# A change to a kernel

A Trainium2 kernel in raw Bass. Each change is traced through the code before it is run; then its result is given, and at the end why.

## The inputs

The reference program's inputs, by name, type and shape:

~~~text
x: float32 [64, 64, 512]
itok_B_0_7: int32 [64]
L0_cond_Wg: float32 [512, 2048]
L0_cond_Wu: float32 [512, 2048]
L0_cond_Wd: float32 [2048, 512]
L0_cond_Ag: float32 [8, 512, 16]
L0_cond_Bg: float32 [8, 16, 2048]
L0_cond_Au: float32 [8, 512, 16]
L0_cond_Bu: float32 [8, 16, 2048]
L0_cond_Ad: float32 [8, 2048, 16]
L0_cond_Bd: float32 [8, 16, 512]
L1_cond_weights: float32 [8, 64, 64]
~~~

## The kernel

This version passes the check below. Parts that the changes do not touch are left out, as marked.

~~~python
from contextlib import ExitStack
import concourse.bass as bass
from concourse import mybir
F32 = mybir.dt.float32
F32R = mybir.dt.float32r
I32 = mybir.dt.int32
ALU = mybir.AluOpType
ACT = mybir.ActivationFunctionType
P = 128
BATCH, SEQ, D, I = 64, 64, 512, 2048
ADAPTERS, RANK = 8, 16
CH = I // P
KT = D // P
GROUPS, GT, HALF = 4, 1024, 512
STEPS = GROUPS * CH
SLOTS = GT // SEQ
QUADS, QS = 4, 4
QT, QR = QS * SEQ, QS * RANK
LATE_T = 5
BLK = 2 * HALF
WB = 2 * P
PIECE = 2
PIECES = CH // PIECE
BC = 2 * WB
GATHER = SLOTS * 16
PAIRS, KC = 16, CH // 2
PPG = PAIRS // GROUPS
HD = D // 2
TR = 2 * RANK
WHI, AHI, WLO, ALO = 0, HD, HD + TR, 2 * HD + TR
WIDE, SLIM = 2 * HD + 2 * TR, 2 * HD
# ... lines 32 to 38 stand in the diff
WD_ORDER = (WDT1, WD11, WDT2, WDN4, WD21, WDT3, WD22)
AD_SLOTS = (WD11, WDT1, WDN4, WD21)
AD_SLOT_AFTER = ((4, 5, 6, 6), (1, 2, 4, 5))
KIB4 = 4096
def cond_resid_kernel(nc, x, xg, idx, packed, wd, a_gu, b_gu, a_d, b_d, w1, slot_mask, tok_mask, eye, out):
    ctx = ExitStack()
    with ctx:
        def sem(name):
            return ctx.enter_context(nc.semaphore(name))
        slab = ctx.enter_context(nc.sbuf_tensor("slab", [P, 53208], F32))
        base = nc.sbuf_base - 53208 * 4
        def at(name, offset, shape, dt=F32):
            return nc.alloc_sbuf_tensor_at(name, shape, dt, offset=base + offset)
        xst = [at(f"xst{k}", k * KIB4, [P, BLK]) for k in range(8)]
        xo_hi = [at(f"xo_hi{k}", 32768 + k * 8192, [P, BLK], F32R) for k in range(7)]
        xo_lo = [at(f"xo_lo{k}", 32768 + k * 8192 + KIB4, [P, BLK], F32R) for k in range(7)]
        raw = [at(f"raw{i}", 90112 + i * KIB4, [P, 4 * WB]) for i in range(2)]
        wsum = at("wsum", 98304, [P, 4 * WB])
        w_hi = [at(f"w_hi{i}", 102400 + i * 14336, [P, 7 * WB], F32R) for i in range(2)]
        w_lo = [at(f"w_lo{i}", 102400 + i * 14336 + 7168, [P, 7 * WB], F32R) for i in range(2)]
        p1_s = at("p1_s", 131072, [P, HALF])
        p5_s = at("p5_s", 133120, [P, HALF])
        u2_s = at("u2_s", 135168, [P, HALF])
        v22 = at("v22", 137216, [P, HALF])
# ... lines 63 to 69 stand in the diff
        t_f = at("t_f", 202752, [P, QT])
        b_raw = at("b_raw", 188416, [P, PIECE, WB])
        b_hl = at("b_hl", 190464, [P, PIECE, BC], F32R)
        hs1, hs2, hs3 = [at(f"hs{i + 1}", 204800 + i * 2048, [P, HALF]) for i in range(3)]
# ... lines 74 to 78 left out
        smask = at("smask", 211200, [P, QS])
# ... lines 80 to 105 left out
        ps = [ctx.enter_context(nc.psum_tensor(f"ps{i}", [P, 2 * D], F32)) for i in range(4)]
        RA = [ps[0][:, 0:D], ps[2][:, 0:D]]
        RB = [ps[0][:, D:2 * D], ps[2][:, D:2 * D]]
        RC = [ps[1][:, 0:D], ps[3][:, 0:D]]
        RD = ps[3][:, D:2 * D]
        RT = ps[1][:, D:2 * D]
        T_BANKS = [RT, RA[1], RB[1], RC[1]]
        h_dram = nc.dram_tensor("h_dram", (PAIRS, PRODUCTS, P, KC, P), F32, kind="Internal").ap()
        wd_dram = nc.dram_tensor("wd_dram", (2, P, KC, HD), F32, kind="Internal").ap()
# ... lines 115 to 121 stand in the diff
        bq0_hi_done, bq0_lo_done = sem("bq0_hi_done"), sem("bq0_lo_done")
        bq_in = [sem(f"bq_in{i}") for i in range(4)]
# ... lines 124 to 134 stand in the diff
        p1_kept, p5_kept, u2_kept = sem("p1_kept"), sem("p5_kept"), sem("u2_kept")
        c11_done, u3_done, v22_done, c12_done = sem("c11_done"), sem("u3_done"), sem("v22_done"), sem("c12_done")
        silu1_done, silu2_done = sem("silu1_done"), sem("silu2_done")
        h1_done, h2_done = sem("h1_done"), sem("h2_done")
# ... lines 139 to 177 left out
        def x_turn(g, k):
            return 7 * g + X_ORDER[g].index(XOPS[k])
        def piece_of(g, k):
            return PIECES - 1 - k if g % 2 else k
        def chunk_of(s):
            g, c = divmod(s, CH)
# ... lines 184 to 186 left out
        def load_no(s):
            return s - PIECE * (s // CH)
        block = ctx.enter_context(nc.Block())
        @block.sync
# ... lines 191 to 199 stand in the diff
                for k in range(4):
                    sp.dma_start(xst[k][:, :], xg[g, :, k]).then_inc(x_in[k], 16)
            def store_op(s, op, tile, col):
                g, k = s // CH, chunk_of(s) // 2
                sp.dma_start(h_dram[PPG * g:PPG * (g + 1), op, :, k, :].rearrange("q p t -> p q t"),
                             tile[:, col:col + HALF].rearrange("p (q t) -> p q t", q=PPG)).then_inc(h_stored[op], 16)
            def store_even(s):
                sp.wait_ge(h1_done, s + 1)
                store_op(s, H11, h_f[0], 0)
            def store_odd(s):
                sp.wait_ge(h2_done, s + 1)
                store_op(s, H22, h_f[1], HALF)
                sp.wait_ge(h1_done, s + 1)
# ... lines 213 to 234 left out
            def load_wd11():
                sp.wait_ge(x_lo_done, 7 * GROUPS)
                load_parts(WD11, WLO, wd[0])
            def load_wd12():
                sp.wait_ge(x_lo_done, 7 * GROUPS)
                sp.wait_ge(t_lo_done, 2 * QUADS * GROUPS)
# ... lines 241 to 245 left out
            def load_wd21_early():
                sp.wait_ge(x_lo_done, 7 * GROUPS)
# ... lines 248 to 370 left out
                sp.wait_ge(y_done[j], p + 1)
                sp.dma_start(out[p, :, j], xs[p % 3][:, j, :]).then_inc(y_last_stored, 16)
            sp.wait_ge(y_last_stored, 32)
        @block.gpsimd
# ... lines 375 to 385 stand in the diff
                pool.dma_start(b_raw[:, :, :], b_gu[(i + 1) % PIECES].rearrange("a r k c -> (a r) k c")).then_inc(b_in, 16)
            def b_lo(i):
                pool.wait_ge(b_hi_done, i + 1)
                pool.tensor_tensor(b_hl[:, :, WB:2 * WB], b_raw[:, :, :], b_hl[:, :, 0:WB].bitcast(F32), ALU.subtract)\
                    .then_inc(b_lo_done, 1)
            def store_b(i):
# ... lines 392 to 402 stand in the diff
                               tile[:, col:col + HALF].rearrange("p (q t) -> p q t", q=PPG)).then_inc(h_stored[op], 16)
            def store_s3(n):
                pool.wait_ge(hs3_done, n + 1)
# ... lines 406 to 446 left out
            def load_mix(p):
# ... lines 448 to 452 left out
                for b in range(QS):
                    a = number(pool, seq_of(p, b))
                    r = SEQ * (b % 2)
                    for part, tile in enumerate((mix_hi, mix_lo)):
                        pool.dma_start(tile[p % 2][r:r + SEQ, b // 2, r:r + SEQ].bitcast(F32),
                                       w1_dram[part, bass.ds(a, 1)].rearrange("a c d -> (a c) d")).then_inc(mix_in[p % 2], 16)
            def store_y(p):
                for j in range(2):
# ... lines 461 to 478 stand in the diff
                if s < PIECES:
                    b_lo(s)
                    store_b(s)
# ... lines 482 to 488 stand in the diff
                    store_tables()
                if s % 2:
# ... lines 491 to 508 left out
        @block.scalar
        def _(act):
# ... lines 511 to 517 stand in the diff
            def hi(dst, src):
                return act.activation(dst, src, ACT.Copy)
            def x_hi(g, k):
# ... lines 521 to 530 stand in the diff
                hi(xo_hi[k][:, :], xst[src][:, :]).then_inc(x_hi_done, 1)
            def w_hi_raw(s):
                act.wait_ge(w_in[s % 2], 16 * (load_no(s) // 2 + 1))
# ... lines 534 to 543 stand in the diff
                    act.wait_ge(b_stored, 16 * i)
                hi(b_hl[:, :, 0:WB], b_raw[:, :, :]).then_inc(b_hi_done, 1)
            def bq0_hi(pair):
                q = slice(2 * pair, 2 * pair + 2)
                act.wait_ge(bq_raw_in[pair], 16 * SLOTS // 2)
                hi(bq[0][:, q, :, 0:WB], bq_raw[:, q, :, :]).then_inc(bq0_hi_done, 1)
            def t_hi(g, q):
                i = g * QUADS + q
                act.wait_ge(t_masked, i + 1)
                if g == 1 and q == 0:
                    act.wait_ge(b_stored, 16 * PIECES)
                if g == GROUPS - 1 and q == 0:
                    act.wait_ge(tab_stored, 16 * 5)
                cols = slice(q * QT, (q + 1) * QT)
                hi(t_st[0][g % 2][0:QR, cols], t_f[0:QR, :]).then_inc(t_hi_done, 1)
# ... lines 559 to 576 stand in the diff
                act.activation(p1_s[:, :], p1_s[:, :], ACT.Silu).then_inc(silu1_done, 1)
            def silu_2(s):
                act.wait_ge(c12_done, s + 1)
                act.activation(u2_s[:, :], u2_s[:, :], ACT.Silu).then_inc(silu2_done, 1)
            def table_hi():
                act.wait_ge(tab_in, 32)
                hi(tab_bd_hi[:, :], tab_bd[:, :]).then_inc(tab_hi_done, 1)
                hi(tab_w1_hi[:, :], tab_w1[:, :]).then_inc(tab_hi_done, 1)
            def wd_hi(op):
# ... lines 586 to 589 left out
                elif op == WDT2:
                    act.wait_ge(t2_done, 4)
                    act.wait_ge(p5_done, STEPS)
# ... lines 593 to 599 left out
            def h_hi(n):
# ... lines 601 to 607 left out
                hi(hh[n % 3][:, :, :], h_raw[n % 4][:, :, :]).then_inc(h_hi_done, 1)
            def ad_hi(p, part):
                op = AD_SLOTS[part]
                if part == 0:
                    act.wait_ge(ad_in, 16 * QS * (p + 1))
                if p == 0:
                    act.wait_ge(wd_hi_done, WD_ORDER.index(op) + 1)
# ... lines 615 to 620 left out
                for w in wd_hl[op]:
                    n = w.shape[1]
                    if op == WDN4:
                        src = ad_diff[:, k:k + n, :].rearrange("p k (s r) -> p k s r", s=2)
                    else:
                        src = ad_raw[:, 2 * j:2 * j + 2, e, k:k + n, :].rearrange("p s k r -> p k s r")
# ... lines 627 to 629 left out
            def td_hi(p, j):
# ... lines 631 to 633 left out
                src = td_m[:, j, :].rearrange("p (s r) -> p s r", s=2)
                hi(td_hl[:, j, :, 0, :], src)
                hi(td_hl[:, j, :, 2, :], src).then_inc(td_hi_done[j], 1)
            def td_turn(p, j):
# ... lines 638 to 642 left out
                ra, rb, rc, rd = banks(p)
                hi(td_t[0:3 * TR, j, :], (rb, rd)[j][0:3 * TR, 3 * P:4 * P]).then_inc(td_t_done[j], 1)
# ... lines 645 to 651 stand in the diff
            def x1_split_hi(p, j):
                if j == 0:
# ... lines 654 to 660 left out
                if p == 0:
                    act.wait_ge(wd_lo_done, WD_ORDER.index(WDT2) + 1)
                hi(x1_hi[:, j, :], xs[p % 3][:, j, :]).then_inc(x1_hi_done[j], 1)
# ... lines 664 to 691 stand in the diff
            hi(eye_r[:, :], eye_f[:, :])
            for s in range(1, STEPS - 1):
                g, c = divmod(s, CH)
                first, last = c == 0 and g > 0, c == CH - 1 and g + 1 < GROUPS
# ... lines 696 to 698 left out
                if more:
                    w_hi_raw(s + 1)
# ... lines 701 to 716 left out
                late = LATE_T if g == 0 else 0
# ... lines 718 to 778 left out
        def _(dve):
            def lo(dst, src, hi):
                return dve.tensor_tensor(dst, src, hi.bitcast(F32), ALU.subtract)
            def x_add(g, k, half):
                dst, a, b, op = ((T3, B22, B12, ALU.subtract), (T1, B12, B11, ALU.subtract),
                                 (T2, B22, T1, ALU.subtract), (NT4, B21, T2, ALU.subtract))[k]
                for src in (a, b):
                    if src < 4:
                        dve.wait_ge(x_in[src], 16 * (g + 1))
                    else:
                        dve.wait_ge(x_added[src], g + 1)
                cols = slice(0, BLK) if half is None else slice(half * HALF, (half + 1) * HALF)
                m = dve.tensor_tensor(xst[dst][:, cols], xst[a][:, cols], xst[b][:, cols], op)
                if half != 0:
                    m.then_inc(x_added[dst], 1)
            def x_lo(g, k):
                dve.wait_ge(x_hi_done, x_turn(g, k) + 1)
                lo(xo_lo[k][:, :], xst[XOPS[k]][:, :], xo_hi[k][:, :]).then_inc(x_lo_done, 1)
            def w_add(s, k):
                r = raw[s % 2]
                c = [r[:, i * WB:(i + 1) * WB] for i in range(4)]
                w = [wsum[:, i * WB:(i + 1) * WB] for i in range(4)]
# ... lines 801 to 820 stand in the diff
                lo(w_lo[s % 2][:, b:b + 2 * WB], wsum[:, a:a + 2 * WB], w_hi[s % 2][:, b:b + 2 * WB])\
                    .then_inc(w_lo_done, 1)
            def t_mask(g, q):
                i = g * QUADS + q
                dve.wait_ge(t_done, i + 1)
                if i:
                    dve.wait_ge(t_lo_done, 2 * i)
                bank = T_BANKS[q] if g == 0 else RT
                dve.tensor_tensor(t_f[:, :].rearrange("p (b t) -> p b t", t=SEQ),
                                  bank[:, 0:QT].rearrange("p (b t) -> p b t", t=SEQ),
                                  smask[:, :].unsqueeze(2).to_broadcast([P, QS, SEQ]), ALU.mult).then_inc(t_masked, 1)
            def t_lo(g, q):
                i = g * QUADS + q
                cols = slice(q * QT, (q + 1) * QT)
                gate, up = t_st[0][g % 2], t_st[1][g % 2]
                dve.wait_ge(t_hi_done, 2 * i + 1)
                lo(gate[QR:P, cols], t_f[0:QR, :], gate[0:QR, cols]).then_inc(t_lo_done, 1)
                dve.wait_ge(t_hi_done, 2 * i + 2)
# ... lines 839 to 859 stand in the diff
                    dve.wait_ge(bq0_lo_done, 2)
                elif s % 2:
# ... lines 862 to 867 left out
                dve.wait_ge(v22_done, s + 1)
                dve.tensor_tensor(h_f[s % 2][:, HALF:GT], u2_s[:, :], v22[:, :], ALU.mult).then_inc(h2_done, 1)
            def make_h1(s):
# ... lines 871 to 875 left out
                dve.tensor_tensor(h_f[s % 2][:, 0:HALF], RA[s % 2], p1_s[:, :], ALU.mult).then_inc(h1_done, 1)
            def make_s3(n):
                dve.wait_ge(h1_done, 2 * n + 1)
                dve.wait_ge(h2_done, 2 * n + 1)
                if n:
                    dve.wait_ge(h_stored[HS3], 16 * n)
                dve.tensor_tensor(hs3[:, :], h_f[0][:, 0:HALF], h_f[0][:, HALF:GT], ALU.subtract).then_inc(hs3_done, 1)
            def make_s1(n):
                dve.wait_ge(h2_done, 2 * n + 2)
                if n:
                    dve.wait_ge(h_stored[HS1], 16 * n)
                dve.tensor_tensor(hs1[:, :], h_f[0][:, HALF:GT], h_f[1][:, HALF:GT], ALU.add).then_inc(hs1_done, 1)
            def make_s2(n):
# ... lines 889 to 891 left out
                dve.tensor_tensor(hs2[:, :], hs1[:, :], h_f[0][:, 0:HALF], ALU.subtract).then_inc(hs2_done, 1)
            def make_s4(n):
                dve.wait_ge(hs2_done, n + 1)
                dve.wait_ge(h1_done, 2 * n + 2)
                dve.wait_ge(h_stored[HS2], 16 * (n + 1))
                dve.tensor_tensor(hs2[:, :], h_f[1][:, 0:HALF], hs2[:, :], ALU.subtract).then_inc(hs4_done, 1)
            def table_lo():
                dve.wait_ge(tab_hi_done, 2)
                dve.tensor_tensor(tab_bd[:, :], tab_bd[:, :], tab_bd_hi[:, :].bitcast(F32), ALU.subtract).then_inc(tab_lo_done, 1)
                dve.tensor_tensor(tab_w1[:, :], tab_w1[:, :], tab_w1_hi[:, :].bitcast(F32), ALU.subtract).then_inc(tab_lo_done, 1)
# ... lines 902 to 904 left out
            def wd_t1(m):
# ... lines 906 to 908 left out
                dve.tensor_tensor(out_t1, quarter(WDT1, m, 0), quarter(WD11, m, WLO), ALU.subtract).then_inc(t1_done, 1)
# ... lines 910 to 947 left out
            def ad_lo(p, part):
# ... lines 949 to 952 left out
                for w in wd_hl[op]:
                    n = w.shape[1]
                    if op == WDN4:
                        src = ad_diff[:, k:k + n, :].rearrange("p k (s r) -> p k s r", s=2)
                    else:
                        src = ad_raw[:, 2 * j:2 * j + 2, e, k:k + n, :].rearrange("p s k r -> p k s r")
# ... lines 959 to 1019 left out
            def x1_split_lo(p, j):
                dve.wait_ge(x1_hi_done[j], p + 1)
                lo(x1_lo[:, j, :], xs[p % 3][:, j, :], x1_hi[:, j, :]).then_inc(x1_lo_done[j], 1)
            def make_y(p, j):
                dve.wait_ge(mixed[j], p + 1)
                ra, rb, rc, rd = banks(p)
                dve.tensor_tensor(xs[p % 3][:, j, :], (rb, rd)[j], xs[p % 3][:, j, :], ALU.add).then_inc(y_done[j], 1)
# ... lines 1027 to 1064 stand in the diff
                more = fresh(s + 1)
                make_h2(s - 1)
                make_h1(s - 1)
# ... lines 1068 to 1088 left out
                late = LATE_T if g == 0 else 0
# ... lines 1090 to 1209 left out
        def _(pe):
            def prod(bank, s, w, k, start):
                a = w * WB
                for kk in range(2):
                    wc, xc = slice(a + kk * P, a + (kk + 1) * P), slice(kk * HALF, (kk + 1) * HALF)
                    st = w_hi[s % 2][:, wc], w_lo[s % 2][:, wc]
                    mv = xo_hi[k][:, xc], xo_lo[k][:, xc]
                    pe.matmul(bank, st[0], mv[0], start=start and kk == 0, stop=False, skip_group_check=True)
                    pe.matmul(bank, st[0], mv[1], start=False, stop=False, skip_group_check=True)
                    m = pe.matmul(bank, st[1], mv[0], start=False, stop=kk == 1, skip_group_check=True)
                return m
            def lora(bank, s, u, pair, start):
                g, c = divmod(s, CH)
                b = bq[(s // PIECE) % 2]
                for part in range(2):
                    for i in range(2):
                        q = pair * 2 + i
                        a = part * WB + u * P
                        m = pe.matmul(bank[:, i * QT:(i + 1) * QT], b[:, q, c % PIECE, a:a + P],
                                      t_st[u][g % 2][:, q * QT:(q + 1) * QT], start=start and part == i == 0,
                                      stop=part == i == 1, skip_group_check=True)
# ... lines 1231 to 1237 stand in the diff
                bank = T_BANKS[q] if g == 0 else RT
                if g:
                    pe.wait_ge(t_masked, i if q else 1)
                a = aq[q if g == 0 else 0]
                n = slice((q % 2) * QT, (q % 2 + 1) * QT)
                for k in range(KT):
                    src = xst[(B11, B12, B21, B22)[2 * (k // 2) + q // 2]][:, (k % 2) * HALF:(k % 2 + 1) * HALF]
# ... lines 1245 to 1302 stand in the diff
                if s % PIECE == 0:
                    n = s // PIECE
                    pe.wait_ge(bq_in[n % 4], GATHER * (n // 4 + (n % 4 > 0)))
                if new:
# ... lines 1307 to 1313 stand in the diff
                if s >= 2:
                    pe.wait_ge(c11_done, s - 1)
                if new:
# ... lines 1317 to 1333 stand in the diff
                lora(RA[par], s, 1, 0, False).then_inc(p4_done, 1)
                late = LATE_T if g == 0 else 0
                if 4 <= c - late < 8 and g + 1 < GROUPS:
                    lora_a(g + 1, c - late - 4)
# ... lines 1338 to 1342 left out
            def down(n, k, start):
                p, i = divmod(n, PRODUCTS)
                ra, rb, rc, rd = banks(p)
                bank = {H11: ra, HS1: rc, H22: rd, HS2: ra, H12: rb, HS3: ra, HS4: rc}[i]
# ... lines 1347 to 1352 left out
            def turn(p, j):
                pe.wait_ge(td_lo_done[j], p + 1)
                ra, rb, rc, rd = banks(p)
                pe.matmul((rb, rd)[j][0:3 * TR, 3 * P:4 * P], td_hl[:, j, :, :, :].rearrange("p s e r -> p (s e r)"),
                          eye_r[:, :], start=False, stop=False, skip_group_check=True).then_inc(td_turned[j], 1)
            def lora_down(p, j, half, bank):
                pe.wait_ge(td_t_done[j], p + 1)
                pe.wait_ge(bd_in[p % 2], 16 * QS * (p // 2 + 1))
                return pe.matmul(bank[:, 0:HD], td_t[0:3 * TR, j, :], bd_m[p % 2][0:3 * TR, j, half * HD:(half + 1) * HD],
                                 start=False, stop=True, skip_group_check=True)
            def mix_tile(p, j):
                pe.wait_ge(mix_in[p % 2], 16 * 2 * QS * (p // 2 + 1))
                pe.wait_ge(x1_lo_done[j], p + 1)
                ra, rb, rc, rd = banks(p)
                bank = (rb, rd)[j]
                pe.matmul(bank, mix_hi[p % 2][:, j, :], x1_hi[:, j, :], start=True, stop=False)
                pe.matmul(bank, mix_lo[p % 2][:, j, :], x1_hi[:, j, :], start=False, stop=False)
                pe.matmul(bank, mix_hi[p % 2][:, j, :], x1_lo[:, j, :], start=False, stop=True).then_inc(mixed[j], 1)
# ... lines 1371 to 1373 left out
            for n in range(PAIRS * PRODUCTS):
                p, i = divmod(n, PRODUCTS)
                ra, rb, rc, rd = banks(p)
                if n == 0:
                    pe.wait_ge(h1_done, STEPS - 1)
                    pe.wait_ge(c11_done, STEPS - 1)
                    pe.wait_ge(c12_done, STEPS - 1)
                if n == PRODUCTS:
                    pe.wait_ge(h1_done, STEPS)
                    pe.wait_ge(c11_done, STEPS)
                    pe.wait_ge(c12_done, STEPS)
                    pe.wait_ge(v22_done, STEPS)
# ... lines 1386 to 1389 left out
                if p == 0:
                    pe.wait_ge(wd_lo_done, WD_ORDER.index(i) + 1)
                if i in AD_SLOTS:
                    pe.wait_ge(ad_lo_done, 4 * p + AD_SLOTS.index(i) + 1)
# ... lines 1394 to 1421 left out
def kernel(x, itok_B_0_7, L0_cond_Wg, L0_cond_Wu, L0_cond_Wd, L0_cond_Ag, L0_cond_Bg, L0_cond_Au,
# ... lines 1423 to 1431 left out
    def lora_a(a, n):
        return np.asarray(a).reshape(ADAPTERS, n, P, RANK).transpose(2, 0, 1, 3)
    def by_chunk(b):
        return np.asarray(b).reshape(ADAPTERS, RANK, PIECES, PIECE, P)
    arrays = {
        "x": ar(xf.reshape(GROUPS, 2, PPG, P, D).transpose(0, 2, 3, 1, 4).reshape(PAIRS, P, 2, D)),
        "xg": ar(xf.reshape(GROUPS, 2, HALF, 2, 2, P).transpose(0, 5, 3, 1, 4, 2).reshape(GROUPS, P, 4, BLK)),
        "idx": ar(np.asarray(itok_B_0_7).reshape(1, BATCH)),
        "packed": ar(np.concatenate([quarter(L0_cond_Wg, 0), quarter(L0_cond_Wg, 1), quarter(L0_cond_Wu, 1),
# ... lines 1441 to 1447 stand in the diff
                  .reshape(ADAPTERS, P, CH * RANK)),
        "b_d": ar(np.asarray(L0_cond_Bd).reshape(P, D)),
        "w1": ar(np.asarray(L1_cond_weights).reshape(P, 2 * P)),
        "slot_mask": (np.arange(P)[:, None] % QS == np.arange(QS)[None, :]).astype(np.float32),
        "tok_mask": (np.arange(P)[:, None] // SEQ == np.arange(TR)[None, :] // RANK).astype(np.float32),
# ... lines 1453 to 1462 left out
~~~

## The check

Each version is built for the chip and then run in the instruction-level simulator with its race detector on. The run must end, and the outputs must be finite and agree with the reference within bounds. A version can fail by a data race, a semaphore race, a deadlock, NaN or inf, wrong values, a read of memory that it has not written, or a refusal by the build. The simulator fills memory that was never written with NaN and refuses most reads of bytes that still belong to an earlier tile.

## Change 1, to the kernel above

~~~diff
--- before.py
+++ after.py
@@ -32,7 +32,7 @@
 B11, B12, B21, B22, T1, T2, T3, NT4 = range(8)
 A11, A12, A22, S1, S2, S3, S4 = range(7)
 XOPS = (B11, T1, T2, B21, T3, B22, NT4)
-X_ORDER = [(B11, B21, T1, T2, T3, B22, NT4)] + [XOPS] * (GROUPS - 1)
+X_ORDER = [(B11, B21, B22, T1, T2, T3, NT4)] + [XOPS] * (GROUPS - 1)
 PRODUCTS = 7
 H11, HS1, H22, HS2, H12, HS3, HS4 = range(PRODUCTS)
 WD11, WDT1, WDN4, WDT2, WD21, WDT3, WD22 = range(PRODUCTS)
@@ -63,7 +63,8 @@
         h_f = [at(f"h_f{i}", 139264 + i * KIB4, [P, GT]) for i in range(2)]
         bq = [at(f"bq{i}", 147456 + i * 16384, [P, QUADS, PIECE, BC], F32R) for i in range(2)]
         t_st = [[at(f"t_st{u}{i}", 180224 + i * 8192 + u * KIB4, [P, GT], F32R) for i in range(2)] for u in range(2)]
-        a_all = at("a_all", 196608, [P, ADAPTERS, KT * 2, RANK])
+        a_raw = [at("a_raw", 196608, [P, QS, KT * 2, RANK])] + [at(f"a_raw_first{q}", 131072 + q * 2048, [P, QS, KT * 2, RANK])
+                                                              for q in range(QUADS)]
         aq = [at("aq", 200704, [P, KT * 2, RANK, QS])] + [at(f"aq{q}", 202752 + q * 2048, [P, KT * 2, RANK, QS])
                                                         for q in range(1, QUADS)]
         bq_raw = at("bq_raw", 139264, [P, QUADS, PIECE, WB])
@@ -115,7 +116,8 @@
         bd_dram = nc.dram_tensor("bd_dram", (ADAPTERS, 3, RANK, D), F32, kind="Internal").ap()
         w1_dram = nc.dram_tensor("w1_dram", (2, ADAPTERS, SEQ, SEQ), F32, kind="Internal").ap()
         b_dram = nc.dram_tensor("b_dram", (PIECES, ADAPTERS, RANK, PIECE * BC), F32, kind="Internal").ap()
-        idx_in, a_in, const_in = sem("idx_in"), sem("a_in"), sem("const_in")
+        idx_in, const_in = sem("idx_in"), sem("const_in")
+        a_in = [sem(f"a_in{q}") for q in range(QUADS)]
         x_in = [sem(f"x_in{k}") for k in range(4)]
         w_in = [sem(f"w_in{i}") for i in range(2)]
         b_in, b_stored, bq_raw_in = sem("b_in"), sem("b_stored"), [sem(f"bq_raw_in{i}") for i in range(2)]
@@ -124,11 +126,11 @@
         h_stored = [sem(f"h_stored{i}") for i in range(PRODUCTS)]
         hs1_done, hs2_done, hs3_done, hs4_done = sem("hs1_done"), sem("hs2_done"), sem("hs3_done"), sem("hs4_done")
         x_added = {k: sem(f"x_added_{n}") for k, n in ((T1, "t1"), (T2, "t2"), (T3, "t3"), (NT4, "nt4"))}
-        t3_first = sem("t3_first")
+        b12_hi_done, b12_lo_done = sem("b12_hi_done"), sem("b12_lo_done")
         x_hi_done, x_lo_done = sem("x_hi_done"), sem("x_lo_done")
         w_added, w_hi_done, w_lo_done = sem("w_added"), sem("w_hi_done"), sem("w_lo_done")
         b_hi_done, b_lo_done = sem("b_hi_done"), sem("b_lo_done")
-        a_gathered, t_done, t_masked = sem("a_gathered"), sem("t_done"), sem("t_masked")
+        a_ordered, t_done, t_masked = sem("a_ordered"), sem("t_done"), sem("t_masked")
         t_hi_done, t_lo_done = sem("t_hi_done"), sem("t_lo_done")
         p1_done, p2_done, p3_done, p4_done = sem("p1_done"), sem("p2_done"), sem("p3_done"), sem("p4_done")
         p5_done, p6_done, p7_done, l22_done = sem("p5_done"), sem("p6_done"), sem("p7_done"), sem("l22_done")
@@ -191,9 +193,11 @@
         def _(sp):
             def load_w(s):
                 n = load_no(s)
-                if n >= 2:
+                if n == 2:
+                    sp.wait_ge(w_lo_done, 3)
+                if n >= 3:
                     sp.wait_ge(w_lo_done, 3 * (n - 2) + 1)
-                    sp.wait_ge(w_added, 4 * (n - 1))
+                    sp.wait_ge(w_added, 4 * (n - 2))
                 sp.dma_start(raw[s % 2][:, :], packed[chunk_of(s)]).then_inc(w_in[s % 2], 16)
             def load_x(g):
                 sp.wait_ge(x_lo_done, 7 * g)
@@ -375,11 +379,15 @@
         def _(pool):
             def gather_a(g, q):
                 if g:
-                    pool.wait_ge(t_done, g * QUADS + q)
+                    pool.wait_ge(a_ordered, g * QUADS + q)
                 for s in range(QS):
                     a = number(pool, g * SLOTS + q * QS + s)
-                    pool.tensor_copy(aq[q if g == 0 else 0][:, :, :, s], a_all[:, bass.ds(a, 1), :, :].rearrange("p a k r -> p (a k) r"))\
-                        .then_inc(a_gathered, 1)
+                    pool.dma_start(a_raw[0 if g else q + 1][:, s, :, :].rearrange("p k r -> p (k r)"),
+                                   a_gu[bass.ds(a, 1)].rearrange("a p c -> (a p) c")).then_inc(a_in[q], 16)
+            def order_a(g, q):
+                pool.wait_ge(a_in[q], 16 * QS * (g + 1))
+                pool.wait_ge(t_done, g * QUADS + q)
+                pool.tensor_copy(aq[0][:, :, :, :], a_raw[0][:, :, :, :].rearrange("p s k r -> p k r s")).then_inc(a_ordered, 1)
             def load_b(i):
                 if i:
                     pool.wait_ge(b_lo_done, i)
@@ -392,11 +400,6 @@
                 pool.wait_ge(b_lo_done, i + 1)
                 pool.dma_start(b_dram[(i + 1) % PIECES].rearrange("a r c -> (a r) c"),
                                b_hl[:, :, :].bitcast(F32).rearrange("p k c -> p (k c)")).then_inc(b_stored, 16)
-            def bq0_lo(pair):
-                q = slice(2 * pair, 2 * pair + 2)
-                pool.wait_ge(bq0_hi_done, pair + 1)
-                pool.tensor_tensor(bq[0][:, q, :, WB:2 * WB], bq_raw[:, q, :, :], bq[0][:, q, :, 0:WB].bitcast(F32),
-                                   ALU.subtract).then_inc(bq0_lo_done, 1)
             def store_sum(s, op, tile, col):
                 g, k = s // CH, chunk_of(s) // 2
                 pool.dma_start(h_dram[PPG * g:PPG * (g + 1), op, :, k, :].rearrange("q p t -> p q t"),
@@ -461,18 +464,14 @@
                     pool.wait_ge(y_done[j], p + 1)
                     pool.dma_start(out[p, :, j], xs[p % 3][:, j, :]).then_inc(y_stored[p % 3], 16)
             load_b(0)
-            pool.wait_ge(x_in[B12], 16)
-            pool.wait_ge(x_in[B22], 16)
-            pool.tensor_tensor(xst[T3][:, :], xst[B22][:, :], xst[B12][:, :], ALU.subtract).then_inc(t3_first, 1)
+            pool.wait_ge(idx_in, 16)
+            for q in range(2):
+                gather_a(0, q)
             b_lo(0)
             store_b(0)
-            pool.wait_ge(idx_in, 16)
-            pool.wait_ge(a_in, 16)
-            for q in range(QUADS):
+            for q in range(2, QUADS):
                 gather_a(0, q)
             load_b(1)
-            for pair in range(2):
-                bq0_lo(pair)
             for s in range(1, STEPS):
                 g, c = divmod(s, CH)
                 late = LATE_T if g == 0 else 0
@@ -482,7 +481,9 @@
                     if s + 1 < PIECES:
                         load_b(s + 1)
                 if g + 1 < GROUPS and 4 <= c - late < 8:
-                    gather_a(g + 1, c - late - 4)
+                    order_a(g + 1, c - late - 4)
+                if g + 1 < GROUPS and 3 <= c - late < 7:
+                    gather_a(g + 1, c - late - 3)
                 if s == 2 * CH:
                     load_tables()
                 if s == 2 * CH + 3:
@@ -511,7 +512,6 @@
             act.dma_start(idx_i[0:1, :], idx).then_inc(idx_in, 16)
             act.dma_start(xst[B21][:, :], xg[0, :, B21]).then_inc(x_in[B21], 16)
             act.dma_start(xst[B22][:, :], xg[0, :, B22]).then_inc(x_in[B22], 16)
-            act.dma_start(a_all[:, :, :, :], a_gu).then_inc(a_in, 16)
             act.dma_start(smask[:, :], slot_mask).then_inc(const_in, 16)
             act.dma_start(tmask[:, :], tok_mask).then_inc(const_in, 16)
             act.dma_start(eye_f[:, :], eye).then_inc(const_in, 16)
@@ -521,10 +521,10 @@
                 src = XOPS[k]
                 if src < 4:
                     act.wait_ge(x_in[src], 16 * (g + 1))
-                elif g == 0 and src == T3:
-                    act.wait_ge(t3_first, 1)
                 else:
-                    act.wait_ge(x_added[src], g if src == T3 else g + 1)
+                    act.wait_ge(x_added[src], g + 1)
+                if g == 0 and src == NT4:
+                    act.wait_ge(p7_done, 1)
                 if g:
                     freed = (p1_done, p5_done, p6_done, p2_done, p7_done, p3_done, p4_done)[k]
                     act.wait_ge(freed, CH * g)
@@ -534,10 +534,20 @@
                 if s >= 2:
                     act.wait_ge(p4_done, s - 1)
                 hi(w_hi[s % 2][:, 0:3 * WB], raw[s % 2][:, 0:3 * WB]).then_inc(w_hi_done, 1)
+            def w_hi_first(part):
+                act.wait_ge(w_in[0], 16)
+                cols = (slice(0, WB), slice(WB, 3 * WB), slice(3 * WB, 4 * WB))[part]
+                hi(w_hi[0][:, cols], raw[0][:, cols]).then_inc(w_hi_done, 1)
+            def x_hi_b12():
+                act.wait_ge(x_in[B12], 16)
+                hi(xo_hi[6][:, :], xst[B12][:, :]).then_inc(b12_hi_done, 1)
             def w_hi_sum(s, half):
-                act.wait_ge(w_added, 4 * load_no(s) + 3 + half)
+                act.wait_ge(w_added, 4 * (load_no(s) - 1) + 3 + half)
                 a = half * 2 * WB
                 hi(w_hi[s % 2][:, 3 * WB + a:5 * WB + a], wsum[:, a:a + 2 * WB]).then_inc(w_hi_done, 1)
+            def order_a_first(q):
+                act.wait_ge(a_in[q], 16 * QS)
+                hi(aq[q][:, :, :, :], a_raw[q + 1][:, :, :, :].rearrange("p s k r -> p k r s")).then_inc(a_ordered, 1)
             def b_hi(i):
                 act.wait_ge(b_in, 16 * (i + 1))
                 if i:
@@ -559,18 +569,16 @@
                 hi(t_st[1][g % 2][QR:P, cols], t_f[QR:P, :]).then_inc(t_hi_done, 1)
             def keep_p1(s):
                 act.wait_ge(p1_done, s + 1)
-                if s:
-                    act.wait_ge(h1_done, s)
+                act.wait_ge(h1_done, s)
                 act.activation(p1_s[:, :], RA[s % 2], ACT.Copy).then_inc(p1_kept, 1)
             def keep_p5(s):
                 act.wait_ge(p5_done, s + 1)
-                if s:
-                    act.wait_ge(u3_done, s)
+                if s >= 2:
+                    act.wait_ge(u3_done, s - 1)
                 act.activation(p5_s[:, :], RC[s % 2], ACT.Copy).then_inc(p5_kept, 1)
             def keep_u2(s):
                 act.wait_ge(p6_done, s + 1)
-                if s:
-                    act.wait_ge(h2_done, s)
+                act.wait_ge(h2_done, s)
                 act.activation(u2_s[:, :], RA[s % 2], ACT.Copy).then_inc(u2_kept, 1)
             def silu_1(s):
                 act.wait_ge(c11_done, s + 1)
@@ -645,7 +653,7 @@
             def clear_mix():
                 act.wait_ge(mix_zero, 1)
                 act.wait_ge(h1_done, STEPS)
-                act.wait_ge(u3_done, STEPS)
+                act.wait_ge(u3_done, STEPS - 1)
                 for i in range(2):
                     hi(mix_hi[i][:, :, :], zeros[:, :, :]).then_inc(mix_clear, 1)
                     hi(mix_lo[i][:, :, :], zeros[:, :, :]).then_inc(mix_clear, 1)
@@ -664,28 +672,30 @@
             def x_first(op):
                 x_hi(0, XOPS.index(op))
             x_first(B11)
-            w_hi_raw(0)
+            w_hi_first(0)
+            w_hi_first(1)
             x_first(B21)
+            w_hi_first(2)
+            x_hi_b12()
+            x_first(B22)
+            order_a_first(0)
             b_hi(0)
-            w_hi_sum(0, 0)
-            keep_p1(0)
+            w_hi_raw(1)
+            order_a_first(1)
             x_first(T1)
+            bq0_hi(0)
             x_first(T2)
-            w_hi_sum(0, 1)
+            t_hi(0, 0)
+            order_a_first(2)
+            w_hi_sum(1, 0)
+            t_hi(0, 1)
+            order_a_first(3)
+            bq0_hi(1)
+            t_hi(0, 2)
             x_first(T3)
-            x_first(B22)
-            t_hi(0, 0)
-            keep_p5(0)
+            w_hi_sum(1, 1)
+            t_hi(0, 3)
             x_first(NT4)
-            t_hi(0, 1)
-            keep_u2(0)
-            w_hi_raw(1)
-            t_hi(0, 2)
-            bq0_hi(0)
-            w_hi_sum(1, 0)
-            t_hi(0, 3)
-            w_hi_sum(1, 1)
-            bq0_hi(1)
             silu_1(0)
             silu_2(0)
             act.wait_ge(const_in, 48)
@@ -801,20 +811,39 @@
                 n = load_no(s)
                 if k == 0:
                     dve.wait_ge(w_in[s % 2], 16 * (n // 2 + 1))
-                    if n:
-                        dve.wait_ge(w_hi_done, 3 * n)
+                    dve.wait_ge(w_hi_done, 3 * n)
                     dve.tensor_tensor(w[0], c[3], c[2], ALU.add).then_inc(w_added, 1)
                 if k == 1:
                     dve.tensor_tensor(w[2], c[0], c[3], ALU.subtract).then_inc(w_added, 1)
                 if k == 2:
-                    dve.wait_ge(w_added, 4 * n + 1)
+                    dve.wait_ge(w_added, 4 * n - 3)
                     dve.tensor_tensor(w[1], w[0], c[0], ALU.subtract).then_inc(w_added, 1)
                 if k == 3:
-                    dve.wait_ge(w_added, 4 * n + 3)
+                    dve.wait_ge(w_added, 4 * n - 1)
                     dve.tensor_tensor(w[3], c[1], w[1], ALU.subtract).then_inc(w_added, 1)
             def w_lo_raw(s):
                 dve.wait_ge(w_hi_done, 3 * load_no(s) + 1)
                 lo(w_lo[s % 2][:, 0:3 * WB], raw[s % 2][:, 0:3 * WB], w_hi[s % 2][:, 0:3 * WB]).then_inc(w_lo_done, 1)
+            def w_lo_first(part):
+                dve.wait_ge(w_hi_done, part + 1)
+                cols = (slice(0, WB), slice(WB, 3 * WB), slice(3 * WB, 4 * WB))[part]
+                lo(w_lo[0][:, cols], raw[0][:, cols], w_hi[0][:, cols]).then_inc(w_lo_done, 1)
+            def x_lo_b12():
+                dve.wait_ge(b12_hi_done, 1)
+                lo(xo_lo[6][:, :], xst[B12][:, :], xo_hi[6][:, :]).then_inc(b12_lo_done, 1)
+            def bq0_lo(pair):
+                q = slice(2 * pair, 2 * pair + 2)
+                dve.wait_ge(bq0_hi_done, pair + 1)
+                lo(bq[0][:, q, :, WB:2 * WB], bq_raw[:, q, :, :], bq[0][:, q, :, 0:WB]).then_inc(bq0_lo_done, 1)
+            def keep_c11_first():
+                dve.wait_ge(p2_done, 1)
+                dve.tensor_copy(p1_s[:, :], RB[0]).then_inc(c11_done, 1)
+            def keep_c22_first():
+                dve.wait_ge(l22_done, 1)
+                dve.tensor_copy(v22[:, :], RD).then_inc(v22_done, 1)
+            def keep_c12_first():
+                dve.wait_ge(p3_done, 1)
+                dve.tensor_copy(u2_s[:, :], RC[0]).then_inc(c12_done, 1)
             def w_lo_sum(s, half):
                 dve.wait_ge(w_hi_done, 3 * load_no(s) + 2 + half)
                 a, b = half * 2 * WB, 3 * WB + half * 2 * WB
@@ -839,21 +868,20 @@
                 lo(up[0:QR, cols], t_f[QR:P, :], up[QR:P, cols]).then_inc(t_lo_done, 1)
             def make_c11(s):
                 dve.wait_ge(p2_done, s + 1)
-                dve.wait_ge(p1_kept, s + 1)
+                dve.wait_ge(p1_kept, s)
                 dve.tensor_tensor(p1_s[:, :], RB[s % 2], p1_s[:, :], ALU.add).then_inc(c11_done, 1)
             def make_u3(s):
                 dve.wait_ge(p7_done, s + 1)
-                dve.wait_ge(p5_kept, s + 1)
-                if s:
-                    dve.wait_ge(h2_done, s)
+                dve.wait_ge(p5_kept, s)
+                dve.wait_ge(h2_done, s)
                 dve.tensor_tensor(v22[:, :], RA[s % 2], p5_s[:, :], ALU.add).then_inc(u3_done, 1)
             def make_c22(s):
                 dve.wait_ge(l22_done, s + 1)
-                dve.wait_ge(u3_done, s + 1)
+                dve.wait_ge(u3_done, s)
                 dve.tensor_tensor(v22[:, :], RD, v22[:, :], ALU.add).then_inc(v22_done, 1)
             def make_c12(s):
                 dve.wait_ge(p3_done, s + 1)
-                dve.wait_ge(u2_kept, s + 1)
+                dve.wait_ge(u2_kept, s)
                 dve.tensor_tensor(u2_s[:, :], RC[s % 2], u2_s[:, :], ALU.add).then_inc(c12_done, 1)
             def make_h2(s):
                 if s < 2:
@@ -1027,38 +1055,39 @@
             def x_first(op):
                 x_lo(0, XOPS.index(op))
             x_first(B11)
-            w_lo_raw(0)
+            w_lo_first(0)
+            w_lo_first(1)
             x_first(B21)
-            for k in range(4):
-                w_add(0, k)
+            w_lo_first(2)
+            x_lo_b12()
+            x_first(B22)
             x_add(0, 1, None)
-            w_lo_sum(0, 0)
             x_add(0, 2, None)
-            x_first(T1)
-            x_first(T2)
-            w_lo_sum(0, 1)
-            dve.wait_ge(const_in, 48)
-            t_mask(0, 0)
-            x_first(T3)
-            t_lo(0, 0)
-            x_add(0, 3, None)
-            x_first(B22)
-            t_mask(0, 1)
-            x_first(NT4)
-            t_lo(0, 1)
             for k in range(4):
                 w_add(1, k)
             w_lo_raw(1)
+            x_first(T1)
+            bq0_lo(0)
+            dve.wait_ge(const_in, 48)
+            t_mask(0, 0)
+            x_first(T2)
+            t_lo(0, 0)
+            w_lo_sum(1, 0)
+            t_mask(0, 1)
+            x_add(0, 0, None)
+            t_lo(0, 1)
             t_mask(0, 2)
-            make_u3(0)
+            bq0_lo(1)
             t_lo(0, 2)
-            w_lo_sum(1, 0)
             t_mask(0, 3)
+            x_first(T3)
             t_lo(0, 3)
+            x_add(0, 3, None)
             w_lo_sum(1, 1)
-            make_c11(0)
-            make_c22(0)
-            make_c12(0)
+            keep_c11_first()
+            x_first(NT4)
+            keep_c22_first()
+            keep_c12_first()
             for s in range(1, STEPS - 1):
                 g, c = divmod(s, CH)
                 first, last = c == 0 and g > 0, c == CH - 1 and g + 1 < GROUPS
@@ -1231,7 +1260,7 @@
                 return m
             def lora_a(g, q):
                 i = g * QUADS + q
-                pe.wait_ge(a_gathered, QS * (i + 1))
+                pe.wait_ge(a_ordered, i + 1)
                 if q == 0:
                     for k in range(4):
                         pe.wait_ge(x_in[k], 16 * (g + 1))
@@ -1245,58 +1274,69 @@
                     m = pe.matmul(bank[:, 0:QT], a[:, k * 2:k * 2 + 2, :, :].rearrange("p u r s -> p (u r s)"),
                                   src[:, n], start=k == 0, stop=k == KT - 1)
                 m.then_inc(t_done, 1)
+            def ready(op):
+                pe.wait_ge(x_lo_done, x_turn(0, XOPS.index(op)) + 1)
+            def plain(bank, w, k, start, x_hi_sem, x_lo_sem, x_count, w_count):
+                wc = [slice(w * WB + kk * P, w * WB + (kk + 1) * P) for kk in range(2)]
+                xc = [slice(kk * HALF, (kk + 1) * HALF) for kk in range(2)]
+                pe.wait_ge(w_hi_done, w_count)
+                pe.wait_ge(x_hi_sem, x_count)
+                for kk in range(2):
+                    pe.matmul(bank, w_hi[0][:, wc[kk]], xo_hi[k][:, xc[kk]], start=start and kk == 0, stop=False,
+                              skip_group_check=True)
+                pe.wait_ge(x_lo_sem, x_count)
+                for kk in range(2):
+                    pe.matmul(bank, w_hi[0][:, wc[kk]], xo_lo[k][:, xc[kk]], start=False, stop=False, skip_group_check=True)
+                pe.wait_ge(w_lo_done, w_count)
+                for kk in range(2):
+                    m = pe.matmul(bank, w_lo[0][:, wc[kk]], xo_hi[k][:, xc[kk]], start=False, stop=kk == 1,
+                                  skip_group_check=True)
+                return m
             def step_0():
-                def ready(op):
-                    pe.wait_ge(x_lo_done, x_turn(0, XOPS.index(op)) + 1)
-                pe.wait_ge(w_lo_done, 1)
-                ready(B11)
-                prod(RA[0], 0, A11, 0, True).then_inc(p1_done, 1)
-                ready(B21)
-                prod(RB[0], 0, A12, 3, True)
+                a11, a12, a22, a21 = range(4)
+                plain(RB[0], a11, 0, True, x_hi_done, x_lo_done, 1, 1).then_inc(p1_done, 1)
+                plain(RB[0], a12, 3, False, x_hi_done, x_lo_done, 2, 2).then_inc(p5_done, 1)
+                plain(RA[0], a22, 3, True, x_hi_done, x_lo_done, 2, 2).then_inc(p6_done, 1)
+                plain(RA[0], a21, 0, False, x_hi_done, x_lo_done, 1, 3)
                 lora_a(0, 0)
+                plain(RC[0], a11, 6, True, b12_hi_done, b12_lo_done, 1, 1)
+                plain(RD, a21, 6, True, b12_hi_done, b12_lo_done, 1, 3).then_inc(p7_done, 1)
                 lora_a(0, 1)
-                pe.wait_ge(w_lo_done, 2)
-                ready(T1)
-                prod(RC[0], 0, S1, 1, True).then_inc(p5_done, 1)
+                plain(RC[0], a12, 5, False, x_hi_done, x_lo_done, 3, 2)
                 lora_a(0, 2)
-                pe.wait_ge(p1_kept, 1)
-                ready(T2)
-                prod(RA[0], 0, S2, 2, False).then_inc(p6_done, 1)
+                plain(RD, a22, 5, False, x_hi_done, x_lo_done, 3, 2)
                 lora_a(0, 3)
-                pe.wait_ge(u2_kept, 1)
-                pe.wait_ge(w_lo_done, 3)
-                ready(T3)
-                prod(RA[0], 0, S3, 4, False).then_inc(p7_done, 1)
-                pe.wait_ge(p5_kept, 1)
-                ready(B22)
-                prod(RC[0], 0, S4, 5, False)
-                pe.wait_ge(u3_done, 1)
-                ready(NT4)
-                prod(RA[0], 0, A22, 6, False)
                 pe.wait_ge(bq0_lo_done, 1)
                 pe.wait_ge(t_lo_done, 4)
                 lora(RB[0], 0, 0, 0, False).then_inc(p2_done, 1)
                 lora(RA[0], 0, 1, 0, False).then_inc(p4_done, 1)
+                first_product(1)
                 pe.wait_ge(bq0_lo_done, 2)
                 pe.wait_ge(t_lo_done, 2 * QUADS)
-                lora(RD, 0, 1, 1, True).then_inc(l22_done, 1)
+                lora(RD, 0, 1, 1, False).then_inc(l22_done, 1)
                 lora(RC[0], 0, 0, 1, False).then_inc(p3_done, 1)
+            def first_product(s):
+                g, c = divmod(s, CH)
+                pe.wait_ge(w_lo_done, 3 * load_no(s) + 1)
+                if c == 0:
+                    pe.wait_ge(x_lo_done, 7 * g + 1)
+                if s == 1:
+                    pe.wait_ge(t_masked, QUADS)
+                if s >= 2:
+                    pe.wait_ge(h1_done, s - 1)
+                prod(RA[s % 2], s, A11, 0, True).then_inc(p1_done, 1)
             def step(s):
                 g, c = divmod(s, CH)
                 par = s % 2
                 new = c == 0
                 n_w = load_no(s)
-                pe.wait_ge(w_lo_done, 3 * n_w + 1)
-                if new:
-                    pe.wait_ge(x_lo_done, 7 * g + 1)
-                if s == 1:
-                    pe.wait_ge(t_masked, QUADS)
-                if s >= 2:
-                    pe.wait_ge(h1_done, s - 1)
-                prod(RA[par], s, A11, 0, True).then_inc(p1_done, 1)
+                if s > 1:
+                    first_product(s)
                 pe.wait_ge(w_lo_done, 3 * n_w + 2)
                 if new:
                     pe.wait_ge(x_lo_done, 7 * g + 2)
+                if s == 1:
+                    ready(T1)
                 if s >= 2:
                     pe.wait_ge(c12_done, s - 1)
                 prod(RC[par], s, S1, 1, True).then_inc(p5_done, 1)
@@ -1307,7 +1347,9 @@
                     pe.wait_ge(t_lo_done, 2 * QUADS * (g + 1))
                 pe.wait_ge(v22_done, s)
                 lora(RD, s, 1, 1, True).then_inc(l22_done, 1)
-                pe.wait_ge(p1_kept, s + 1)
+                pe.wait_ge(p1_kept, s)
+                if s == 1:
+                    ready(T2)
                 if new:
                     pe.wait_ge(x_lo_done, 7 * g + 3)
                 prod(RA[par], s, S2, 2, False).then_inc(p6_done, 1)
@@ -1317,17 +1359,21 @@
                     pe.wait_ge(x_lo_done, 7 * g + 4)
                 prod(RB[par], s, A12, 3, True)
                 lora(RB[par], s, 0, 0, False).then_inc(p2_done, 1)
-                pe.wait_ge(u2_kept, s + 1)
+                pe.wait_ge(u2_kept, s)
                 pe.wait_ge(w_lo_done, 3 * n_w + 3)
+                if s == 1:
+                    ready(T3)
                 if new:
                     pe.wait_ge(x_lo_done, 7 * g + 5)
                 prod(RA[par], s, S3, 4, False).then_inc(p7_done, 1)
-                pe.wait_ge(p5_kept, s + 1)
+                pe.wait_ge(p5_kept, s)
                 if new:
                     pe.wait_ge(x_lo_done, 7 * g + 6)
                 prod(RC[par], s, S4, 5, False)
                 lora(RC[par], s, 0, 1, False).then_inc(p3_done, 1)
-                pe.wait_ge(u3_done, s + 1)
+                pe.wait_ge(u3_done, s)
+                if s == 1:
+                    ready(NT4)
                 if new:
                     pe.wait_ge(x_lo_done, 7 * g + 7)
                 prod(RA[par], s, A22, 6, False)
@@ -1441,7 +1487,7 @@
                                      quarter(L0_cond_Wu, 0)], axis=2)),
         "wd": ar(np.asarray(L0_cond_Wd).reshape(KC, 2, P, 2, HD).transpose(1, 3, 2, 0, 4).reshape(4, P, KC, HD)),
         "a_gu": ar(np.stack([lora_a(L0_cond_Ag, KT), lora_a(L0_cond_Au, KT)], axis=3)
-                   .reshape(P, ADAPTERS, KT * 2, RANK)),
+                   .reshape(P, ADAPTERS, KT * 2 * RANK).transpose(1, 0, 2)),
         "b_gu": ar(np.stack([by_chunk(L0_cond_Bg), by_chunk(L0_cond_Bu)], axis=4)
                    .transpose(2, 0, 1, 3, 4, 5).reshape(PIECES, ADAPTERS, RANK, PIECE, WB)),
         "a_d": ar(lora_a(L0_cond_Ad, CH).reshape(P, ADAPTERS, KC, 2, RANK).transpose(1, 0, 3, 2, 4)
~~~

### Trace

1. Hunks in order.
 - X_ORDER[0] becomes B11, B21, B22, T1, T2, T3, NT4.
 - `a_all` goes. `a_raw[0]` is at 196608, and `a_raw_first{q}` at 131072 + 2048q.
 - `a_in` becomes four semaphores; `b12_*` and `a_ordered` are new; `t3_first` and `a_gathered` go.
 - `load_w` thresholds shift.
 - Pool gathers A by DMA, then reorders. Its `bq0_lo` and T3 subtract move to DVE.
 - ACT gets `w_hi_first`, `x_hi_b12`, `order_a_first` and a new prologue. `keep_p5`'s wait drops by one, as does `clear_mix`'s.
 - DVE gets matching halves and three `keep_*_first`.
 - PE step 0 becomes eight plain products, and `first_product(1)` moves inside it.
 - Host `a_gu` becomes (8, 128, 128).

2. Space. `a_raw` holds 4·8·16·4 = 2048 B, so `a_raw[0]` spans 196608–198656, inside the old 4096 B of `a_all`. The four first buffers cover `p1_s`, `p5_s`, `u2_s` and `v22` exactly, ending at 139264, where `bq_raw` begins. `w_lo[1]` ends at 131072. There is no overlap with data live at the start.

3. Can a kept copy overwrite A before it is read? The first writer of `p1_s` waits `p2_done` 1. PE signals that after `lora_a(0, 3)`, which waits `a_ordered` 4, so all four ACT reads are finished. `v22` waits `l22_done`, `u2_s` waits `p3_done`, and `p5_s` is first written by `keep_p5(1)` after `p5_done` 2. All lie later on PE, where matmuls complete in order.

4. A layout. The host array is P, A, (k, u, r), then transposed to A first. One adapter is [128, 128], matching `"p k r -> p (k r)"`. The reorder gives k, r, s with s innermost, the shape of `aq`. ACT and Pool touch only SBUF here, in fp32.

5. `a_in[q]`: four DMAs give 64, the value `order_a_first` waits for. `gather_a(1, q)` waits `a_ordered` 4+q, so the second 64 cannot mix with the first. Group 1: at c=8 gather q0 waits 4; at c=9 `order_a(1,0)` waits 128 and `t_done` 4, then gather q1 waits 5. The last order is at c=12. Group 2 starts at 8. `aq[0]` is protected by `t_done`, and `a_raw[0]` by `a_ordered`. ACT's four increments all precede Pool's first.

6. Algebra of step 0. Packed order is Wg0, Wg1, Wu1, Wu0, matching `a11, a12, a22, a21 = range(4)`. RB = a11·B11 + a12·B21, the gate for the first half. RA = a22·B21 + a21·B11, the up for the first half. RC = a11·B12 + a12·B22; RD = a21·B12 + a22·B22. `make_h1` multiplies RA by silu(`p1_s`), and `make_h2` multiplies `v22` by silu(`u2_s`). The loras add gate pair 0, up pair 0, up pair 1, gate pair 1. This agrees.

7. PSUM starts. Each bank gets `start` only on its first matmul; the rest and the loras pass False. The skill's PSUM page on `has_written` says that such writes accumulate where the bit is set, and all 512 columns were written. RD's lora is now False in step 0, correctly, since RD holds products.

8. Counts in `plain`. Hi and lo of w: A11 is 1, A12 with A22 is 2, A21 is 3. x: B11 1, B21 2, B22 3. The a21 product asks x 1, w 3; the a12 product on k=5 asks x 3, w 2. Each matches the printed ACT and DVE order.

9. B12 borrows slot 6. Is NT4 early? `x_hi(0, 6)` waits `p7_done` 1, which sits on the RD product, after both uses of slot 6. PE had waited `b12_lo_done`, so the DVE read of `xo_hi[6]` is ordered too. DVE's NT4 lo waits `x_hi_done` 7.

10. w counters. w_added begins at load 1, values 1–4. With n=1, k=2 waits 1 and k=3 waits 3; `w_hi_sum` waits 3 and 4. n=2 gives 5 and 7. `load_w` n=2 waits `w_lo_done` 3, the end of all raw[0] reads; n=3 waits `w_lo_done` 4 and `w_added` 4. `w_hi_raw(2)` waits `p4_done` 1, after every plain product.

11. Could the prologue hang? ACT through `order_a_first(0)` needs Pool's gather, issued before `b_lo(0)`. `b_hi(0)` frees Pool for q 2, 3. ACT's T1, T2 need DVE's T1, T2 adds, placed after B22. `bq0_hi(0)` precedes t_hi(0,0). DVE `bq0_lo(0)`, t_mask(0,0) needs `t_done` 1; PE reaches it with `a_ordered` 1. t_lo(0,0) needs t_hi(0,0), then w_lo_sum(1,0) needs ACT's sum, which follows `order_a_first(2)` only. DVE t_mask(0,1) needs `t_done` 2, then add T3. t_hi(0,1), `order_a_first(3)` and `bq0_hi(1)` precede t_hi(0,2), so DVE's `bq0_lo(1)` passes. T3 hi needs only add T3. t_hi(0,3) needs t_mask(0,3), placed before DVE's T3 lo. NT4 add follows t_lo(0,3), then `w_lo_sum(1,1)` is ready. No cycle appears.

12. End of the prologue: `keep_c11_first` waits `p2_done`, which needs `bq0_lo_done` 1 and `t_lo_done` 4. PE then runs `first_product(1)`: `w_lo_done` 4, `t_masked` 4, both earlier. Its bank RA[1] was T_BANKS[1], already read. l22 and p3 need bq0 2 and t_lo 8, then the two DVE copies run in that order.

13. Step 1. `ready` asks x_lo 4, 5, 6, 7 before T1, T2, T3, NT4. `p1_kept`, `p5_kept`, `u2_kept` and `u3_done` are asked at s=1, their first increment being step 1's. `keep_p1(1)` waits `h1_done` 1, `make_u3(1)` waits `h2_done` 1, `make_c22` waits `u3_done` s. `keep_p5(2)` waits `u3_done` 1. The middle s=20 gives 20 throughout; the final total for u3 is STEPS−1, as in `clear_mix`.

14. x_added[T3] now gets one increment per group on DVE, and `x_hi` waits g+1. `load_x(1)` waits `x_lo_done` 7, after t_mask(0,3) on DVE had seen `t_done` 4 and after the T3 add, so xst reads are over.

15. PSUM conflicts: t_mask reads RT, RA[1], RB[1], RC[1] while PE writes RC[0], RD, RB[0], RA[0] or another of T_BANKS; each is one 2 KiB bank. `keep_c11_first` on RB[0] runs beside PE in RA and RD. `h_f` over `bq_raw` is still behind `bq0_lo_done` 2.

16. Left-out lines might hold final totals of `w_added` or the kept semaphores, now four or one lower. None printed asks for the old totals, and `clear_mix` was adjusted. The loader of `bq_raw` is also unseen.

17. Weighing. No fault was found. The riskiest access is the A gather into the bytes of `p1_s` to `v22`, closed by `pe.wait_ge(a_ordered, i + 1)` ahead of p2. Next is slot 6, closed by `act.wait_ge(p7_done, 1)`. The forecast is a pass, with the remaining doubt on unseen totals.

Verdict before the run: it passes the check (chance of passing: 83 in 100).

### Result

The version passed the check.

## Why change 1 passed

A near version failed with a data race:

~~~text
RaceCondition: Single-core race (core 0)
WRITE(a_raw_90) without proper synchronization with prior op READ(a_raw_90) which is Pool instruction #65, but this WRITE is only synchronized with Pool instructions through #55. The current op is SDMA packets on SWDGE queue 0 (qPoolDynamic) engines 0,1,2,3,4,5,6,7,8,9,10,11,12,13,14,15 (#51 on engine 0).
Prior Instruction I-6389 :  PL TensorCopy wait:S[t_done]>=4 out=[dt.float32@aq_95_set:[[512, 128], [1, 512]]] in=[dt.float32@a_raw_90_set:[[512, 128], [1, 128], [128, 4]]]  update:S[a_ordered]++1
[cut]
~~~

From that version to this one:

~~~diff
--- before.py
+++ after.py
@@ -379,4 +379,6 @@
         def _(pool):
             def gather_a(g, q):
+                if g:
+                    pool.wait_ge(a_ordered, g * QUADS + q)
                 for s in range(QS):
                     a = number(pool, g * SLOTS + q * QS + s)
~~~

The place easiest to break is the reuse of `a_raw[0]` from group 1 on. Pool fills it by DMA in `gather_a`, and `order_a` reads it with a Pool `tensor_copy`. A loop trip with `c - late` of 4 to 6 calls `order_a` for one q and then `gather_a` for the next, which writes the same bytes.

The line that keeps this right is `pool.wait_ge(a_ordered, g * QUADS + q)` under `if g:`. ACT's four `order_a_first` calls bring `a_ordered` to 4. `gather_a(1, 0)` asks 4, and `gather_a(1, 1)` asks 5, the value `order_a(1, 0)` sets when its read is complete.

The near version has no such wait. Its message names READ(a_raw_90) by a TensorCopy with `wait:S[t_done]>=4` and `update:S[a_ordered]++1`, which is `order_a(1, 0)`, Pool instruction #65. The unordered WRITE is SDMA traffic on qPoolDynamic, synchronized only through #55; it is likely the gather for q = 1, since the message does not print that DMA.

The deciding rule is in the message and in the Trainium skill's GPSIMD page: completion gates what waits on the semaphore, not the next Pool instruction. The first gathers need no such wait, because each has its own `a_raw[q + 1]`.

On a chip. No chip run of this version is shown, and a pass in the simulator leaves that open.

The trace in hindsight. The forecast was right. Step 5 decided it: it runs the gathers and orders at c = 8 and 9, with waits 4 and 5, and states that `a_raw[0]` is protected by `a_ordered`. The near run confirms exactly that protection. Step 17 ranked another access as riskiest, the first gathers over `p1_s` to `v22`.

Step 13 is false in "The middle s=20 gives 20 throughout": `keep_p5(20)` waits `u3_done` 19, by `act.wait_ge(u3_done, s - 1)`. The recounts in steps 2, 8, 9, 10 and 14 agree with the code.

The doubt in step 16 about left-out totals and the unseen `bq_raw` loader is settled by the pass for the simulator only.

To carry over. When a buffer that was loaded once becomes one that a Pool-issued DMA refills each trip, check that a semaphore wait or an explicit drain ahead of the DMA covers the completion of the Pool compute instruction that last read it; queue position behind that instruction is not enough.
